# A change to a kernel

A Trainium2 kernel in raw Bass. Each change is traced through the code before it is run; then its result is given, and at the end why.

## The inputs

From the reference program:

~~~python
kernel_name = 'mk_seq_preln_d1_jaxref_r8_62a4be'
~~~

The reference program's inputs, by name, type and shape:

~~~text
L0_attn_hidden_states: float32 [8, 512, 128]
L0_attn_Wq: float32 [128, 1024]
L0_attn_Wk: float32 [128, 1024]
L0_attn_Wv: float32 [128, 1024]
L0_attn_Wo: float32 [1024, 128]
L0_attn_rel_bias: float32 [32, 16]
L0_ffn_keys: float32 [16, 128]
L0_ffn_w1: float32 [16, 512, 128]
L0_ffn_b1: float32 [16, 512]
L0_ffn_w2: float32 [16, 128, 512]
L0_ffn_b2: float32 [16, 128]
L0_ffn_rw: float32 [16, 128]
L0_ffn_rb: float32 [16]
~~~

## The kernel

This version passes the check below. Parts that the changes do not touch are left out, as marked.

~~~python
from contextlib import ExitStack
import concourse.bass as bass
from concourse import mybir
F32 = mybir.dt.float32
F32R = mybir.dt.float32r
BF16 = mybir.dt.bfloat16
U32 = mybir.dt.uint32
I32 = mybir.dt.int32
ALU = mybir.AluOpType
ACT = mybir.ActivationFunctionType
AX = mybir.AxisListType
P = 128
DH = 64
TC = 4
TOP = 4
EPS = 1e-5
BIG = 3.0e38
def layer_kernel(nc, x, wq, wk, wv, wo, rel_bias, onehot, ident, expert_no, before_tok, region, home_row, pad,
                 block_no, upto, seg_row, par_step, experts, b2, keys_t, rw_t, rb, out):
    T, D = x.shape
    S = TC * P
    NB = T // S
    LAST = NB - 1
    NCH = T // P
    H = wq.shape[1] // DH
    NPR = H // 2
    NE = rb.shape[1]
    F = experts.shape[2] * P // (P + D + 1)
    FC = F // P
    NBUCKET = rel_bias.shape[0]
    ROLL = 2 * S
    STRIP = S + (TC - 1) * P
    NEAR = 3 * P
    FAR = (STRIP - NEAR) // 2
    VW = 2 * P
# ... lines 36 to 41 stand in the diff
    UN = 8
    NBLK = (T * TOP + NE * (BLK - 1)) // BLK
    NTAB = -(-NBLK // UN) * UN
# ... lines 45 to 50 left out
    LAG = 2
    BCH = 512 // BLK
    W2, B1, B2 = F, 2 * F, 2 * F + FC
    EW = B2 + D
    CH_D = TC // 2
# ... lines 56 to 59 left out
    with ExitStack() as ctx:
        def sb(name, shape, dt=F32, stack=ctx):
            return stack.enter_context(nc.sbuf_tensor(name, shape, dt))
        def sem(name):
            return ctx.enter_context(nc.semaphore(name))
        x_all = sb("x_all", [P, NCH, D])
        idn = sb("idn", [P, P])
# ... lines 67 to 70 left out
        rstd = sb("rstd", [P, 2, TC])
        xt = sb("xt", [P, S])
        keys_sb = sb("keys_sb", [P, NE])
        rw_sb = sb("rw_sb", [P, NE])
        keys2 = sb("keys2", [P, NE])
        rk = sb("rk", [P, NE])
        lrow = sb("lrow", [P, NE])
        lconst = sb("lconst", [P, NE])
        ones = sb("ones", [P, P])
# ... lines 80 to 108 left out
        free = sb("free", [P, TC, NE])
        slotf = sb("slotf", [P, TC, TOP])
# ... lines 111 to 117 stand in the diff
        params = shared[:, 0:NE * EW]
        attn = ctx.enter_context(ExitStack())
        xn = xt[:].rearrange("p (c d) -> p c d", c=TC)
        xnt_hi = sb("xnt_hi", [P, S], F32R, attn)
        xnt_lo = sb("xnt_lo", [P, S], F32R, attn)
        w_hi = [sb(f"w{n}_hi", [P, H * DH], F32R, attn)[:] for n in "kqv"]
        w_lo = [sb(f"w{n}_lo", [P, H * DH], F32R, attn)[:] for n in "kqv"]
        wo_sb = sb("wo_sb", [P, NPR, D], stack=attn)
        rb_sb = sb("rb_sb", [NBUCKET, H], stack=attn)
        k_hi, k_lo = sb("k_hi", [P, 2, S], F32R, attn), sb("k_lo", [P, 2, S], F32R, attn)
        q_hi, q_lo = sb("q_hi", [P, 2, S], F32R, attn), sb("q_lo", [P, 2, S], F32R, attn)
        v_sb = sb("v_sb", [P, 2, TC, VW], stack=attn)
# ... lines 130 to 145 stand in the diff
        banks = [ctx.enter_context(nc.psum_tensor(f"bank{n}", [P, 512], F32)) for n in range(8)]
        ps_s, ps_t, ps_a, ps_o = banks[0:4], banks[4:6], banks[6], banks[7]
        ld_x0, ld_x1, ld_x, ld_c, ld_w = sem("ld_x0"), sem("ld_x1"), sem("ld_x"), sem("ld_c"), [sem(f"ld_w{n}") for n in "kqv"]
        ld_wo, roll_st, ld_strip = sem("ld_wo"), sem("roll_st"), [sem(f"ld_strip{g}") for g in range(H // TC)]
        ld_r, one_rdy, bf_rdy = sem("ld_r"), sem("one_rdy"), sem("bf_rdy")
        w_hi_rdy, w_lo_rdy = sem("w_hi_rdy"), sem("w_lo_rdy")
        roll_mm, roll_cp = sem("roll_mm"), sem("roll_cp")
        far_mm, far_cp, far_rdy, far_late = sem("far_mm"), sem("far_cp"), sem("far_rdy"), sem("far_late")
        half_rdy = sem("half_rdy")
        st_rdy, mv_rdy, ve_rdy, rstd_rdy, xn_rdy = (sem(n) for n in ("st_rdy", "mv_rdy", "ve_rdy", "rstd_rdy", "xn_rdy"))
        xt_rdy, xhi_rdy, xlo_rdy = sem("xt_rdy"), sem("xhi_rdy"), sem("xlo_rdy")
        k_rdy, q_rdy, v_rdy = sem("k_rdy"), sem("q_rdy"), sem("v_rdy")
        khi_rdy, klo_rdy, qhi_rdy, qlo_rdy, v_cp = (sem(n) for n in ("khi_rdy", "klo_rdy", "qhi_rdy", "qlo_rdy", "v_cp"))
# ... lines 159 to 165 stand in the diff
            "xt2_rdy", "xcp_rdy", "l_rdy", "lg_rdy", "top_rdy", "idx_rdy"))
        diff_rdy, idxf_rdy, ev_rdy, es_rdy, ei_rdy, wt_rdy = (sem(n) for n in (
            "diff_rdy", "idxf_rdy", "ev_rdy", "es_rdy", "ei_rdy", "wt_rdy"))
        pick_rdy, mask_rdy, rank_rdy, free_rdy, carry_rdy, sel_rdy, slotf_rdy, slot_rdy = (sem(n) for n in (
            "pick_rdy", "mask_rdy", "rank_rdy", "free_rdy", "carry_rdy", "sel_rdy", "slotf_rdy", "slot_rdy"))
        copy_rdy, sent = sem("copy_rdy"), [sem("sent_even"), sem("sent_odd")]
        ld_ex, tab, at_rdy = sem("ld_ex"), sem("tab"), sem("at_rdy")
        def far_strips(a, first, end):
            return strips[:, first:end, a * (FAR + NEAR):a * (FAR + NEAR) + FAR]
        def far_bias(a, first, end):
            return far_sb[:, a, first:end].unsqueeze(2).broadcast_to([P, end - first, FAR])
        def pair_after(b, i, k):
            return divmod(b * NPR + i + k, NPR)
        def before(b, i, k):
            return divmod(b * NPR + i - k, NPR)
# ... lines 181 to 187 stand in the diff
                    step(b, i)
            drain()
        def exists(b):
            return b >= 0
        def goes_on(b):
            return b <= LAST
# ... lines 194 to 200 left out
        def route_pe(pe, n, stage_no):
            to = route_bank(n)
            if stage_no == 0:
                pe.wait_ge(xn2, (n + 1) * TC)
                for c in range(TC):
                    mm = pe.transpose(to[:, c * P:(c + 1) * P], copies[:, c, 0, 0:D], idn[:])
                mm.then_inc(xt2_rdy, 1)
            elif stage_no == 1:
                pe.wait_ge(xcp_rdy, n + 1)
                for c in range(TC):
                    mm = pe.matmul(to[:, c * NE:(c + 1) * NE], xt[:, c * P:(c + 1) * P], rk[:], start=True, stop=True)
                mm.then_inc(l_rdy, 1)
            else:
                pe.wait_ge(mask_rdy, n + 1)
                pe.matmul(to[:, 0:TC * NE], before_bf[:], mask[:].rearrange("p c e -> p (c e)"),
                          start=True, stop=False, skip_group_check=True)
                for c in range(TC):
                    mm = pe.matmul(to[:, (c + 1) * NE:(TC + 1) * NE], ones_bf[:],
                                   mask[:, c:c + 1, :].broadcast_to([P, TC - c, NE]),
                                   start=False, stop=True, skip_group_check=True)
                mm.then_inc(rank_rdy, 1)
        SCATTERS = TC * TOP
        SENT = SCATTERS // 2 * 16
        def route_pool(pool, n, stage_no):
# ... lines 225 to 268 left out
        def route_dve(dve, n, stage_no):
# ... lines 270 to 309 left out
            elif stage_no == 12:
                dve.wait_ge(ei_rdy, n + 1)
                dve.tensor_tensor(wt[:, bass.ds(n * TC, TC), :], ev[:], einv[:].unsqueeze(2).broadcast_to([P, TC, TOP]),
                                  ALU.mult).then_inc(wt_rdy, 1)
            elif stage_no == 13:
                dve.wait_ge(rank_rdy, n + 1)
                dve.tensor_tensor(free[:], route_bank(n)[:, 0:TC * NE].rearrange("p (c e) -> p c e", e=NE),
                                  carry[:].unsqueeze(1).broadcast_to([P, TC, NE]), ALU.add).then_inc(free_rdy, 1)
# ... lines 318 to 324 stand in the diff
                dve.wait_ge(sel_rdy, n + 1)
                dve.tensor_reduce(slotf[:], picked[:], AX.X, ALU.add).then_inc(slotf_rdy, 1)
            else:
                dve.wait_ge(slotf_rdy, n + 1)
                dve.tensor_copy(slot[:], slotf[:].rearrange("p c k -> p (c k)")).then_inc(slot_rdy, 1)
                dve.wait_ge(carry_rdy, n + 1)
        ROUTE_STAGES = 17
        def early_table(dve, stage_no):
# ... lines 333 to 355 left out
            elif stage_no == 4:
                dve.wait_ge(tab, 8)
                dve.tensor_scalar(par_at[:, 0:EARLY], eob[:], float(NE - 1), float(EW), ALU.min, ALU.mult).then_inc(at_rdy, 1)
                dve.tensor_tensor(past, past, jump16[:].unsqueeze(1).broadcast_to([1, EARLY, NE]), ALU.mult).then_inc(tab, 1)
            else:
                dve.wait_ge(tab, 9)
                dve.tensor_reduce(hops16[:], past, AX.X, ALU.add).then_inc(tab, 1)
                dve.wait_ge(tab, 10)
# ... lines 364 to 379 stand in the diff
        def _(sp):
            sp.dma_start(rb_sb[:], rel_bias).then_inc(ld_c, 16)
            sp.dma_start(onehot_sb, onehot.rearrange("n (a m) -> n a m", a=2)).then_inc(ld_c, 16)
            sp.dma_start(x_all[:, 0:TC, :], x[0:S].rearrange("(n p) d -> p n d", p=P)).then_inc(ld_x0, 16)
            sp.dma_start(idn[:], ident).then_inc(ld_c, 16)
            for n, w in enumerate((wk, wq, wv)):
                sp.dma_start(stage[n], w).then_inc(ld_w[n], 16)
# ... lines 387 to 393 left out
            def load_expert(e):
                sp.dma_start(params[:, e * EW:e * EW + B2], experts[e]).then_inc(ld_ex, 16)
                sp.dma_start(params[:, e * EW + B2:(e + 1) * EW], b2[e:e + 1, :].broadcast_to([P, D])).then_inc(ld_ex, 16)
            load_strips(0)
            sp.dma_start(x_all[:, TC:2 * TC, :], x[S:2 * S].rearrange("(n p) d -> p n d", p=P)).then_inc(ld_x1, 16)
            for to, src in ((keys_sb, keys_t), (rw_sb, rw_t), (lrow, rb.broadcast_to([P, NE])), (eno, expert_no), (before_sb, before_tok),
# ... lines 400 to 402 left out
                sp.dma_start(to[:], src).then_inc(ld_r, 16)
            load_strips(1)
# ... lines 405 to 421 stand in the diff
            pool.memset(ones[:], 1.0).then_inc(one_rdy, 1)
            pool.memset(ones_bf[:], 1.0).then_inc(one_rdy, 1)
            pool.wait_ge(half_rdy, 1)
            def rsqrt(n):
                pool.wait_ge(ve_rdy, n + 1)
                pool.tensor_tensor(rstd[:, 0], var_eps[:, 0], minus_half[:], ALU.pow).then_inc(rstd_rdy, 1)
            def normalise_probs(b, i, v):
                pool.wait_ge(rinv_rdy, b * VISITS + i * TC + v + 1)
                pool.nop(nofuse=True)
                for hh in range(2):
                    tile = prob[:, v, hh, :]
                    pool.tensor_scalar(tile, tile, rinv[:, 2 * v + hh:2 * v + hh + 1], 1.0, ALU.mult, ALU.mult)\
                        .then_inc(norm_rdy, 1)
            def step(b, i):
                for v in range(TC):
                    normalise_probs(b, i, v)
                    if (i, v) == (1, 0) and b < LAST:
                        rsqrt(b + 1)
# ... lines 440 to 445 stand in the diff
                pool.tensor_copy(far_strips(a, H // 2, H), far_bias(a, H // 2, H)).then_inc(far_late, 1)
            pool.wait_ge(ld_r, LD_R)
            run_steps(step, lambda: None)
        @block.scalar
# ... lines 450 to 456 stand in the diff
            def queries_hi(b, i, bank):
                act.wait_ge(q_rdy, b * NPR + i + 1)
                act.activation(q_hi[:, i % 2, :], bank[:], ACT.Copy).then_inc(qhi_rdy, 1)
            def values(b, i, bank):
                act.wait_ge(v_rdy, b * NPR + i + 1)
                act.activation(v_sb[:, i // 2 % 2, 2 * (i % 2):2 * (i % 2) + 2, :].rearrange("p c d -> p (c d)"), bank[:],
                               ACT.Copy).then_inc(v_cp, 1)
            def exps(b, i, v, hh):
                n = 2 * v + hh
# ... lines 466 to 518 stand in the diff
            weights_hi(0)
            weights_hi(1)
            act.wait_ge(far_mm, 1)
            act.activation(far_sb, ps_t[1][:, 0:2 * H].rearrange("p (a h) -> p a h", a=2), ACT.Copy).then_inc(far_cp, 1)
            tokens_hi(0)
            for a in range(2):
                act.wait_ge(roll_mm, a + 1)
                act.activation(roll_sb[:, a, :], ps_s[a][0:H, :], ACT.Copy).then_inc(roll_cp, 1)
            weights_hi(2)
            act.wait_ge(far_cp, 1)
            act.activation(far_strips(0, 0, H // 2), far_bias(0, 0, H // 2), ACT.Copy).then_inc(far_rdy, 1)
            keys_hi(0, 0, ps_s[2])
            queries_hi(0, 0, ps_o)
            run_steps(step, drain)
        @block.vector
# ... lines 534 to 540 stand in the diff
            def queries_lo(b, i, bank):
                dve.wait_ge(qhi_rdy, b * NPR + i + 1)
# ... lines 543 to 550 stand in the diff
                    if i % (TC // 2) == 0:
                        dve.wait_ge(ld_strip[2 * i // TC], 16)
                    if i == NPR // 2:
                        dve.wait_ge(far_late, 2)
                    dve.nop(nofuse=True)
                dve.tensor_tensor_reduce(prob[:, v, hh, :], score_bank(v, hh)[:], strips[:, 2 * i + hh, v * P:v * P + S],
                                         -1.0, BIG, ALU.add, ALU.min, nmax[:, n:n + 1]).then_inc(neg_rdy, 1)
# ... lines 558 to 570 stand in the diff
                    dve.wait_ge(ld_r, LD_R)
                    dve.tensor_copy(before_bf[:], before_sb).then_inc(bf_rdy, 1)
                    dve.tensor_tensor(keys2[:], keys_sb[:], keys_sb[:], ALU.mult).then_inc(k2_rdy, 1)
# ... lines 574 to 591 stand in the diff
                    if i == 0:
                        for stage_no in range(3):
                            moments_of(dve, b + 1, 0, stage_no, st_rdy, mv_rdy, ve_rdy)
                    if i == 5:
                        normalise(dve, b + 1, 0, xn, rstd_rdy, xn_rdy)
                if exists(b - 1):
                    for stage_no in ROUTE_DVE.get(i, ()):
                        route_dve(dve, b - 1, stage_no)
                if b == LAST:
# ... lines 601 to 638 stand in the diff
                moments_of(dve, 0, 0, stage_no, st_rdy, mv_rdy, ve_rdy)
            normalise(dve, 0, 0, xn, rstd_rdy, xn_rdy)
            def weights_lo(n):
                dve.wait_ge(w_hi_rdy, n + 1)
                dve.tensor_tensor(w_lo[n], stage[n], w_hi[n].bitcast(F32), ALU.subtract).then_inc(w_lo_rdy, 1)
# ... lines 644 to 649 left out
            dve.tensor_copy(far_strips(1, 0, H // 2), far_bias(1, 0, H // 2)).then_inc(far_rdy, 1)
            weights_lo(2)
            dve.wait_ge(far_rdy, 2)
            run_steps(step, drain)
        @block.tensor
        def _(pe):
# ... lines 656 to 662 stand in the diff
                pe.matmul(to, a_hi, b_lo, start=False, stop=False)
                return pe.matmul(to, a_hi, b_hi, start=False, stop=True)
            def project_k(i, bank):
                cols = slice(i * P, (i + 1) * P)
                three(bank[:], w_hi[0][:, cols], w_lo[0][:, cols], xnt_hi[:], xnt_lo[:]).then_inc(k_rdy, 1)
# ... lines 668 to 670 left out
            def project_v(i, bank):
                cols = slice(i // 2 * VW, (i // 2 + 1) * VW)
                for a in range(2):
                    c = 2 * (i % 2) + a
                    tok = slice(c * P, (c + 1) * P)
                    mm = three(bank[:, a * VW:(a + 1) * VW], xnt_hi[:, tok], xnt_lo[:, tok],
                               w_hi[2][:, cols], w_lo[2][:, cols])
                mm.then_inc(v_rdy, 1)
            def scores(b, i, v):
                done = b * CHUNKS + TILES * i + 2 * v - 2
                if done > 0:
                    pe.wait_ge(neg_rdy, done)
                if v == 0:
                    pe.wait_ge(klo_rdy, b * NPR + i + 1)
                    pe.wait_ge(qlo_rdy, b * NPR + i + 1)
                terms = ((q_lo, k_hi), (q_hi, k_lo), (q_hi, k_hi))
                for m, (q, k) in enumerate(terms):
                    for hh in range(2):
                        rows = slice(DH * hh, DH * hh + DH)
                        mm = pe.matmul(score_bank(v, hh)[:], q[rows, i % 2, v * P:(v + 1) * P], k[rows, i % 2, :],
                                       start=(m == 0), stop=(m == 2))
# ... lines 692 to 757 stand in the diff
                if exists(one[0]):
                    weights_t(*one, 2)
                if n == 0:
# ... lines 761 to 767 stand in the diff
                if exists(two[0]):
                    project_out(*two)
                if exists(one[0]):
                    weights_t(*one, 3)
# ... lines 772 to 808 stand in the diff
            for a, m in ((0, 0), (1, ROLL // 2 - 1)):
                mm = pe.matmul(ps_t[1][:, a * H:(a + 1) * H], onehot_sb[:, a, m:m + 1].broadcast_to([NBUCKET, P]), rb_sb[:],
                               start=True, stop=True)
            mm.then_inc(far_mm, 1)
            tokens_t(0)
# ... lines 814 to 820 stand in the diff
            pe.wait_ge(far_cp, 1)
            run_steps(step, drain)
        phase.close()
        attn.close()
# ... lines 825 to 864 left out
        def run_blocks(eng, step, drain, regs=None, table=None, rest=None):
# ... lines 866 to 898 left out
        def _(sp):
# ... lines 900 to 914 left out
            def step(m, j):
                if isinstance(m, int) and m == UN:
                    load_table()
                if isinstance(m, int) and m == PADS:
                    fill_up()
                if not isinstance(m, int) or m >= UN:
                    sp.wait_ge(xbt_rdy, m - UN + 1)
                    sp.wait_ge(home_rdy, m - UN + 1)
                row = sp.snap(rows[LAG + j], min_val=0, max_val=NE * REGION)
                sp.dma_start(xb[:, j], xs_dram[bass.ds(row, BLK), :].rearrange("(p c) d -> p c d", c=BC)).then_inc(ld_xb[j], 16)
# ... lines 925 to 950 left out
        def _(pool):
            route_pool(pool, LAST, "rstd")
            route_pool(pool, LAST, "copy")
            def step(m, j):
                pool.wait_ge(home_rdy, m + 1)
                pool.wait_ge(yb_rdy, m + 1)
                pool.nop(nofuse=True)
                for c in range(BC):
                    pool.indirect_dma_start(y_dram, bass.IndirectOffsetOnAxis(ap=home[:, j, c:c + 1], axis=0), yb[:, j, c, :],
                                            None, bounds_check=TOP * T - 1, oob_is_err=False).then_inc(y_sent[j], 16)
                if isinstance(m, int):
                    for q in TAIL_POOL.get(m, ()):
                        route_pool(pool, LAST, q)
            run_blocks(pool, step, lambda: None)
            for n in range(NB):
                here = x_all[:, n * TC + CH_D:(n + 1) * TC, :]
# ... lines 967 to 972 left out
        def _(act):
# ... lines 974 to 976 left out
            at = [act.alloc_register(f"a_at{j}") for j in range(LAG + UN)]
# ... lines 978 to 990 left out
            def step(m, j):
                turned_hi(m, j)
                weights_hi(m, j)
                if isinstance(m, int) and m in TAIL_ACT:
                    route_act(act, LAST, TAIL_ACT[m])
                if starts(m, 1):
                    gelu(m - 1, j - 1)
# ... lines 998 to 1007 left out
        def _(dve):
# ... lines 1009 to 1059 left out
            at = [dve.alloc_register(f"v_at{j}") for j in range(LAG + UN)]
# ... lines 1061 to 1078 left out
            def step(m, j):
                if not isinstance(m, int) or m >= UN:
                    dve.wait_ge(y_sent[j], (m - j) * (BC * 16 // UN))
                turned_lo(m, j)
                weights_lo(m, j)
                if isinstance(m, int):
                    for stage_no in TAIL_DVE.get(m, ()):
                        route_dve(dve, LAST, stage_no)
                    if m in TAIL_TABLE:
                        table(TAIL_TABLE[m])
                if starts(m, LAG):
                    finish(m - LAG, j - LAG)
# ... lines 1091 to 1096 left out
            for n in range(NB):
                for k in range(TOP):
                    dve.wait_ge(ld_y[n % YB][k], 16 * (n // YB + 1))
                    for c in range(CH_D):
                        if k:
                            dve.wait_ge(sum_d, n * SUM_D + (k - 1) * CH_D + c + 1)
                        here = x_all[:, n * TC + c, :]
# ... lines 1104 to 1106 left out
        def _(pe):
            pe.wait_ge(ld_ex, LD_EX)
            pe.wait_ge(at_rdy, 2)
            at = [pe.alloc_register(f"p_at{j}") for j in range(LAG + UN)]
            def turn(m, q):
# ... lines 1112 to 1115 left out
                for c in range(BC):
                    mm = pe.transpose(ps_xt[:, c * P:(c + 1) * P], xb[:, j, c, 0:D], idn[:])
                mm.then_inc(xbt_rdy, 1)
            def hidden(m, q):
# ... lines 1120 to 1124 left out
                for f in range(FC):
# ... lines 1126 to 1128 left out
                    mm = pe.matmul(to, w1_hi[:, q % 2, units], hi, start=False, stop=True)
# ... lines 1130 to 1141 left out
            def step(m, j):
                turn(m, j)
                if isinstance(m, int) and m in TAIL_PE:
                    if TAIL_PE[m] == 2:
                        pe.wait_ge(lg_rdy, NB)
                    route_pe(pe, LAST, TAIL_PE[m])
                if starts(m, 1):
                    hidden(m - 1, j - 1)
                if starts(m, LAG):
                    second(m - LAG, j - LAG)
# ... lines 1152 to 1158 left out
def kernel(**inputs):
# ... lines 1160 to 1165 left out
    B, S, D = hs.shape
    NBUCKET, H = a["L0_attn_rel_bias"].shape
    E, F, _ = a["L0_ffn_w1"].shape
# ... lines 1169 to 1207 left out
~~~

## The check

Each version is built for the chip and then run in the instruction-level simulator with its race detector on. The run must end, and the outputs must be finite and agree with the reference within bounds. A version can fail by a data race, a semaphore race, a deadlock, NaN or inf, wrong values, a read of memory that it has not written, or a refusal by the build. The simulator fills memory that was never written with NaN and refuses most reads of bytes that still belong to an earlier tile.

## Change 1, to the kernel above

~~~diff
--- before.py
+++ after.py
@@ -36,6 +36,7 @@
     TILES = 2 * TC
     CHUNKS = NPR * TILES
     VISITS = NPR * TC
+    BK = P // TC
     BC = 2
     BLK = BC * P
     REGION = T + BLK
@@ -111,7 +112,7 @@
         slot = sb("slot", [P, TC * TOP], I32)
         copies = sb("copies", [P, TC, 2, D + 1])
         PROBS = 2 * TC * S
-        AHEAD = max(0, NE * EW - (H - 2) * STRIP)
+        AHEAD = max(0, NE * EW - (H - 1) * STRIP)
         shared = sb("shared", [P, AHEAD + H * STRIP + PROBS])
         strips = shared[:, AHEAD:AHEAD + H * STRIP].rearrange("p (h m) -> p h m", h=H)
         prob = shared[:, AHEAD + H * STRIP:].rearrange("p (c h s) -> p c h s", c=TC, h=2)
@@ -130,16 +131,20 @@
         nmax = sb("nmax", [P, TILES], stack=attn)
         rsum = sb("rsum", [P, TILES], stack=attn)
         rinv = sb("rinv", [P, TILES], stack=attn)
-        probt = sb("probt", [P, 2, TC, S], stack=attn)
+        turned = sb("turned", [P, 2, TC, TC, 2, BK], stack=attn)
+        pt_d = sb("pt_d", [P, 2, TC, TC, 2, BK], stack=attn)
+        pt_e = sb("pt_e", [P, 2, TC, 2 * P], stack=attn)
         ctxt = sb("ctxt", [P, S], stack=attn)
         late = sb("late", [P, P + 2 * H], stack=attn)
-        stage = [probt[:, n // 2, n % 2 * 2:n % 2 * 2 + 2, :].rearrange("p a m -> p (a m)") for n in range(3)]
+        stage = [turned[:, n].rearrange("p k j h r -> p (k j h r)") for n in range(2)]
+        stage.append(pt_e[:].rearrange("p h j q -> p (h j q)")[:, 0:H * DH])
         scratch = shared[:, AHEAD + H * STRIP:]
         onehot_sb = scratch[0:NBUCKET, 0:ROLL].rearrange("p (a m) -> p a m", a=2)
         roll_sb = scratch[0:H, ROLL:2 * ROLL].rearrange("p (a m) -> p a m", a=2)
         before_sb = late[:, 0:P]
         far_sb = late[:, P:P + 2 * H].rearrange("p (a h) -> p a h", a=2)
         roll_dram = nc.dram_tensor("roll_dram", [H, ROLL], F32, kind="Internal").ap()
+        pt_dram = nc.dram_tensor("pt_dram", [2, 2, P, TC, TC * 2 * BK], F32, kind="Internal").ap()
         xs_dram = nc.dram_tensor("xs_dram", [NE * REGION + BLK, D + 1], F32, kind="Internal").ap()
         y_dram = nc.dram_tensor("y_dram", [TOP * T, D], F32, kind="Internal").ap()
         y_rows = y_dram.rearrange("(n p k c) d -> n p k c d", p=P, k=TOP, c=TC)
@@ -159,7 +164,8 @@
         s_rdy, neg_rdy, exp_rdy, rinv_rdy, norm_rdy = (sem(n) for n in
                                                        ("s_rdy", "neg_rdy", "exp_rdy", "rinv_rdy", "norm_rdy"))
         t_rdy, pt_act, pt_dve = sem("t_rdy"), sem("pt_act"), sem("pt_dve")
-        c_rdy, c_cp, o_rdy, o_cp, ot_rdy, res_rdy = (sem(n) for n in ("c_rdy", "c_cp", "o_rdy", "o_cp", "ot_rdy", "res_rdy"))
+        tr_rdy, pt_wr, pt_rd = sem("tr_rdy"), [sem(f"pt_wr{v}") for v in range(2)], [sem(f"pt_rd{v}") for v in range(2)]
+        c_rdy, c_cp, o_rdy, res_rdy = (sem(n) for n in ("c_rdy", "c_cp", "o_rdy", "res_rdy"))
         k2_rdy, kk_rdy, rk_rdy, lc_rdy = sem("k2_rdy"), sem("kk_rdy"), sem("rk_rdy"), sem("lc_rdy")
         st2, mv2, ve2, rstd2, xn2 = (sem(n) for n in ("st2", "mv2", "ve2", "rstd2", "xn2"))
         xt2_rdy, xcp_rdy, l_rdy, lg_rdy, top_rdy, idx_rdy = (sem(n) for n in (
@@ -181,7 +187,7 @@
         def score_bank(v, hh):
             return ps_s[(2 * v + hh) % 4]
         def route_bank(n):
-            return ps_a if n == LAST else ps_t[0]
+            return ps_a if n == LAST else ps_t[1]
         def run_steps(step, drain):
             for b in range(NB):
                 for i in range(NPR):
@@ -318,7 +324,7 @@
             elif stage_no == 14:
                 dve.wait_ge(free_rdy, n + 1)
                 dve.tensor_tensor(carry[:], route_bank(n)[:, TC * NE:(TC + 1) * NE], carry[:], ALU.add).then_inc(carry_rdy, 1)
-                dve.wait_ge(mask_rdy, n + 1)
+                dve.wait_ge(pick_rdy, n + 1)
                 dve.tensor_tensor(picked[:], picked[:], free[:].unsqueeze(2).broadcast_to([P, TC, TOP, NE]),
                                   ALU.mult).then_inc(sel_rdy, 1)
             elif stage_no == 15:
@@ -364,16 +370,20 @@
                 dve.scalar_tensor_tensor(row_at[:, 0:EARLY], blkno_sb[:, 0:EARLY], float(BLK), hops16[:], ALU.mult, ALU.add)\
                     .then_inc(at_rdy, 1)
         EARLY_TABLE = {5: (0, 1), 6: (2, 3), 7: (4, 5)}
-        ROUTE_DVE = {1: (0, 1, 2), 2: (3,), 4: (5, 6, 7, 8, 9), 5: (10, 11, 12)}
-        ROUTE_DVE_MID = {3: (4,), 4: (13, 14, 15, 16)}
+        ROUTE_DVE = {2: (0, 1, 2), 3: (3,), 4: (5, 6, 7, 8, 9), 5: (15, 16), 6: (10, 11, 12)}
+        ROUTE_DVE_FIRST = {4: (4,), 5: (13, 14)}
         ROUTE_PE = {3: 0}
         ROUTE_PE_MID = {3: 1, 4: 2}
         ROUTE_ACT = {3: 0, 5: 1}
-        ROUTE_POOL = {(2, 0): ("rstd",), (3, 0): ("copy",)}
+        ROUTE_POOL = {(2, 0): ("rstd",), (3, 1): ("copy",)}
         SCATTER_AT = 5 * TC + 1
-        for q in range(SCATTERS):
-            g = SCATTER_AT + q * (VISITS - SCATTER_AT) // SCATTERS
-            ROUTE_POOL[g // TC, g % TC] = ROUTE_POOL.get((g // TC, g % TC), ()) + (q,)
+        def scatters_at(b, i, v):
+            here = i * TC + v - SCATTER_AT
+            for n, at in ((b - 2, here + VISITS), (b - 1, here)):
+                span = VISITS - SCATTER_AT if n == LAST - 1 else VISITS - SCATTER_AT + TC + 2
+                if exists(n) and 0 <= at < span:
+                    for q in range(at * SCATTERS // span, (at + 1) * SCATTERS // span):
+                        yield n, q
         phase = ctx.enter_context(ExitStack())
         block = phase.enter_context(nc.Block())
         @block.sync
@@ -405,17 +415,36 @@
             sp.dma_start(wo_sb[:], wo.rearrange("(n p) d -> p n d", p=P)).then_inc(ld_wo, 16)
             for g in range(2, H // TC):
                 load_strips(g)
-            for n in range(2, NB):
-                sp.dma_start(x_all[:, n * TC:(n + 1) * TC, :],
-                             x[n * S:(n + 1) * S].rearrange("(n p) d -> p n d", p=P)).then_inc(ld_x, 16)
+            def turn_weights(b, i):
+                n = b * NPR + i
+                for v in range(2):
+                    sp.wait_ge(tr_rdy, 4 * n + 2 * v + 2)
+                    if n >= 2:
+                        sp.wait_ge(pt_rd[v], 16 * (n - 1))
+                    for a in range(TC):
+                        sp.dma_start(pt_dram[n % 2, v].rearrange("(k c) a e -> a c k e", k=TC)[a],
+                                     turned[a * BK:(a + 1) * BK, v].rearrange("c k j h r -> c k (j h r)")).then_inc(pt_wr[v], 16)
+                if n:
+                    sp.wait_ge(c_rdy, n)
+                for v in range(2):
+                    sp.wait_ge(pt_wr[v], 64 * (n + 1))
+                    sp.dma_start(pt_d[:, v].rearrange("p a j h r -> p (a j h r)"),
+                                 pt_dram[n % 2, v].rearrange("p a e -> p (a e)")).then_inc(pt_rd[v], 16)
             free_to = [AHEAD + 2 * STRIP * (i + 1) for i in range(NPR)]
-            e = 0
-            for i in range(NPR):
-                sp.wait_ge(neg_rdy, LAST * CHUNKS + (i + 1) * TILES)
-                while e < NE and (e + 1) * EW <= free_to[i]:
-                    load_expert(e)
-                    e += 1
-            assert e == NE
+            loaded = [0]
+            def step(b, i):
+                turn_weights(b, i)
+                n = b * NPR + i + 1
+                if 2 <= n < NB:
+                    sp.dma_start(x_all[:, n * TC:(n + 1) * TC, :],
+                                 x[n * S:(n + 1) * S].rearrange("(n p) d -> p n d", p=P)).then_inc(ld_x, 16)
+                if b == LAST:
+                    sp.wait_ge(neg_rdy, LAST * CHUNKS + (i + 1) * TILES)
+                    while loaded[0] < NE and (loaded[0] + 1) * EW <= free_to[i]:
+                        load_expert(loaded[0])
+                        loaded[0] += 1
+            run_steps(step, lambda: None)
+            assert loaded[0] == NE
         @block.gpsimd
         def _(pool):
             pool.memset(minus_half[:], -0.5).then_inc(half_rdy, 1)
@@ -440,6 +469,8 @@
                     if exists(b - 1):
                         for stage_no in ROUTE_POOL.get((i, v), ()):
                             route_pool(pool, b - 1, stage_no)
+                    for n, q in scatters_at(b, i, v):
+                        route_pool(pool, n, q)
             rsqrt(0)
             pool.wait_ge(far_cp, 1)
             for a in range(2):
@@ -450,7 +481,7 @@
         def _(act):
             def tokens_hi(n):
                 act.wait_ge(xt_rdy, n + 1)
-                act.activation(xnt_hi[:], ps_t[0][:], ACT.Copy).then_inc(xhi_rdy, 1)
+                act.activation(xnt_hi[:], ps_t[1][:], ACT.Copy).then_inc(xhi_rdy, 1)
             def keys_hi(b, i, bank):
                 act.wait_ge(k_rdy, b * NPR + i + 1)
                 act.activation(k_hi[:, i % 2, :], bank[:], ACT.Copy).then_inc(khi_rdy, 1)
@@ -466,53 +497,47 @@
                 act.wait_ge(neg_rdy, b * CHUNKS + TILES * i + n + 1)
                 act.activation(prob[:, v, hh, :], prob[:, v, hh, :], ACT.Exp,
                                bias=nmax[:, n:n + 1], scale=-1.0, accum_out=rsum[:, n:n + 1]).then_inc(exp_rdy, 1)
-            def weights_t(b, i, v):
-                act.wait_ge(t_rdy, b * CHUNKS + TILES * i + 2 * v + 2)
-                act.activation(probt[:, 1, :, v * P:(v + 1) * P], ps_t[1][:].rearrange("p (j q) -> p j q", j=TC), ACT.Copy)\
+            def weights_t(b, i, v, hh):
+                act.wait_ge(t_rdy, (b * NPR + i) * 4 + 2 * (v - 2) + hh + 1)
+                act.activation(pt_e[:, hh, :, (v - 2) * P:(v - 1) * P], ps_t[hh][:].rearrange("p (j q) -> p j q", j=TC), ACT.Copy)\
                     .then_inc(pt_act, 1)
             def context(b, i):
                 act.wait_ge(c_rdy, b * NPR + i + 1)
                 act.activation(ctxt[:, ::-1], ps_a[:], ACT.Copy).then_inc(c_cp, 1)
-            def outputs_t(b):
-                act.wait_ge(o_rdy, b + 1)
-                act.activation(xt[:], ps_o[:], ACT.Copy).then_inc(o_cp, 1)
             def step(b, i):
-                one, up, later = before(b, i, 1), pair_after(b, i, 1), pair_after(b, i, 2)
+                one, two, up = before(b, i, 1), before(b, i, 2), pair_after(b, i, 1)
+                if i == NPR - 1 and b < LAST:
+                    tokens_hi(b + 1)
+                if exists(two[0]):
+                    context(*two)
                 exps(b, i, 0, 0)
                 exps(b, i, 0, 1)
                 if exists(one[0]):
-                    weights_t(*one, 2)
+                    weights_t(*one, 2, 0)
                 if (b, i) == (0, 0):
-                    keys_hi(0, 1, ps_a)
                     values(0, 0, ps_t[1])
                 if goes_on(up[0]):
                     values(*up, ps_a)
-                if i == 1 and exists(b - 1):
-                    outputs_t(b - 1)
                 exps(b, i, 1, 0)
+                if exists(one[0]):
+                    weights_t(*one, 3, 0)
+                exps(b, i, 1, 1)
                 if goes_on(up[0]):
                     queries_hi(*up, ps_a)
+                    keys_hi(*up, ps_t[0])
                 if exists(one[0]):
-                    weights_t(*one, 3)
-                exps(b, i, 1, 1)
-                if i == 6 and b < LAST:
-                    tokens_hi(b + 1)
+                    weights_t(*one, 3, 1)
                 if i in ROUTE_ACT and exists(b - 1):
                     route_act(act, b - 1, ROUTE_ACT[i])
                 for v in (2, 3):
                     for hh in range(2):
                         exps(b, i, v, hh)
-                if exists(one[0]):
-                    context(*one)
-                weights_t(b, i, 0)
-                if goes_on(later[0]):
-                    keys_hi(*later, ps_a)
-                weights_t(b, i, 1)
             def drain():
-                weights_t(LAST, NPR - 1, 2)
-                weights_t(LAST, NPR - 1, 3)
+                context(LAST, NPR - 2)
+                weights_t(LAST, NPR - 1, 2, 0)
+                weights_t(LAST, NPR - 1, 3, 0)
+                weights_t(LAST, NPR - 1, 3, 1)
                 context(LAST, NPR - 1)
-                outputs_t(LAST)
             def weights_hi(n):
                 act.wait_ge(ld_w[n], 16)
                 act.activation(w_hi[n], stage[n], ACT.Copy).then_inc(w_hi_rdy, 1)
@@ -534,7 +559,7 @@
         def _(dve):
             def tokens_lo(n):
                 dve.wait_ge(xhi_rdy, n + 1)
-                dve.tensor_tensor(xnt_lo[:], ps_t[0][:], xnt_hi[:].bitcast(F32), ALU.subtract).then_inc(xlo_rdy, 1)
+                dve.tensor_tensor(xnt_lo[:], ps_t[1][:], xnt_hi[:].bitcast(F32), ALU.subtract).then_inc(xlo_rdy, 1)
             def keys_lo(b, i, bank):
                 dve.wait_ge(khi_rdy, b * NPR + i + 1)
                 dve.tensor_tensor(k_lo[:, i % 2, :], bank[:], k_hi[:, i % 2, :].bitcast(F32), ALU.subtract).then_inc(klo_rdy, 1)
@@ -543,8 +568,8 @@
                 dve.tensor_tensor(q_lo[:, i % 2, :], bank[:], q_hi[:, i % 2, :].bitcast(F32), ALU.subtract).then_inc(qlo_rdy, 1)
             def scores(b, i, v, hh):
                 n = 2 * v + hh
-                if hh == 0 and (b, i) != (0, 0):
-                    dve.wait_ge(t_rdy, b * CHUNKS + TILES * (i - 1) + n + 2)
+                if v >= 2 and hh == 0 and (b, i) != (0, 0):
+                    dve.wait_ge(t_rdy, (b * NPR + i - 1) * 4 + 2 * (v - 2) + 2)
                 dve.wait_ge(s_rdy, b * CHUNKS + TILES * i + n + 1)
                 dve.nop(nofuse=True)
                 if b == 0 and n == 0:
@@ -558,13 +583,24 @@
             def reciprocal(b, i, v):
                 dve.wait_ge(exp_rdy, b * CHUNKS + TILES * i + 2 * v + 2)
                 dve.reciprocal(rinv[:, 2 * v:2 * v + 2], rsum[:, 2 * v:2 * v + 2]).then_inc(rinv_rdy, 1)
-            def weights_t(b, i, v):
-                dve.wait_ge(t_rdy, b * CHUNKS + TILES * i + 2 * v + 1)
-                dve.tensor_copy(probt[:, 0, :, v * P:(v + 1) * P], ps_t[0][:].rearrange("p (j q) -> p j q", j=TC))\
+            def weights_t(b, i, v, hh):
+                dve.wait_ge(t_rdy, (b * NPR + i) * 4 + 2 * (v - 2) + hh + 1)
+                dve.tensor_copy(pt_e[:, hh, :, (v - 2) * P:(v - 1) * P], ps_t[hh][:].rearrange("p (j q) -> p j q", j=TC))\
                     .then_inc(pt_dve, 1)
+            def turn_blocks(b, i, v):
+                if later_turn(b, i):
+                    dve.wait_ge(pt_wr[v], 64 * (b * NPR + i))
+                for hh in range(2):
+                    dve.wait_ge(norm_rdy, b * CHUNKS + TILES * i + 2 * v + hh + 1)
+                    if hh == 0:
+                        dve.nop(nofuse=True)
+                    dve.transpose(turned[:, v, :, :, hh, :].rearrange("p k j r -> p j k r"),
+                                  prob[:, v, hh, :].rearrange("p (j k c) -> p j k c", k=TC, c=BK)).then_inc(tr_rdy, 1)
+            def later_turn(b, i):
+                return b * NPR + i > 0
             def residual(b):
-                dve.wait_ge(ot_rdy, b + 1)
-                dve.tensor_tensor(x_all[:, bass.ds(b * TC, TC), :], ps_t[0][:].rearrange("p (c d) -> p c d", c=TC),
+                dve.wait_ge(o_rdy, b + 1)
+                dve.tensor_tensor(x_all[:, bass.ds(b * TC, TC), :], ps_o[:].rearrange("p (c d) -> p c d", c=TC),
                                   x_all[:, bass.ds(b * TC, TC), :], ALU.add).then_inc(res_rdy, 1)
             def routing_constants(part):
                 if part == 0:
@@ -574,18 +610,22 @@
                     dve.scalar_tensor_tensor(rk[:], keys_sb[:], 2.0, rw_sb[:], ALU.mult, ALU.add).then_inc(rk_rdy, 1)
                 else:
                     dve.wait_ge(kk_rdy, 1)
-                    dve.tensor_tensor(lconst[:], lrow[:], ps_t[0][:, 0:NE], ALU.subtract).then_inc(lc_rdy, 1)
+                    dve.tensor_tensor(lconst[:], lrow[:], ps_t[1][:, 0:NE], ALU.subtract).then_inc(lc_rdy, 1)
+            def first(b, i):
+                if i == NPR - 1 and b < LAST:
+                    tokens_lo(b + 1)
+                if (b, i) == (0, 2):
+                    routing_constants(1)
+                if exists(b - 1):
+                    for stage_no in ROUTE_DVE_FIRST.get(i, ()):
+                        route_dve(dve, b - 1, stage_no)
             def extras(b, i):
                 if i == 1 and exists(b - 1):
                     residual(b - 1)
-                if i == 6 and b < LAST:
-                    tokens_lo(b + 1)
                 if b == 0:
                     if i == 0:
                         routing_constants(0)
                         dve.wait_ge(ld_x1, 16)
-                    if i == 2:
-                        routing_constants(1)
                     if i == NPR - 1:
                         dve.wait_ge(ld_x, 16 * (NB - 2))
                 if b < LAST:
@@ -601,38 +641,30 @@
                     for stage_no in EARLY_TABLE.get(i, ()):
                         early_table(dve, stage_no)
             def step(b, i):
-                one, up, later = before(b, i, 1), pair_after(b, i, 1), pair_after(b, i, 2)
+                one, up = before(b, i, 1), pair_after(b, i, 1)
+                first(b, i)
                 scores(b, i, 0, 0)
                 scores(b, i, 0, 1)
+                scores(b, i, 1, 0)
+                scores(b, i, 1, 1)
+                reciprocal(b, i, 0)
                 if exists(one[0]):
-                    weights_t(*one, 2)
-                if (b, i) == (0, 0):
-                    keys_lo(0, 1, ps_a)
-                scores(b, i, 1, 0)
-                reciprocal(b, i, 0)
-                scores(b, i, 1, 1)
-                if exists(one[0]):
-                    weights_t(*one, 3)
+                    weights_t(*one, 2, 1)
+                extras(b, i)
+                turn_blocks(b, i, 0)
+                reciprocal(b, i, 1)
                 if goes_on(up[0]):
                     queries_lo(*up, ps_a)
+                    keys_lo(*up, ps_t[0])
                 scores(b, i, 2, 0)
-                reciprocal(b, i, 1)
                 scores(b, i, 2, 1)
+                turn_blocks(b, i, 1)
                 scores(b, i, 3, 0)
                 scores(b, i, 3, 1)
                 reciprocal(b, i, 2)
-                extras(b, i)
-                weights_t(b, i, 0)
                 reciprocal(b, i, 3)
-                if exists(b - 1):
-                    for stage_no in ROUTE_DVE_MID.get(i, ()):
-                        route_dve(dve, b - 1, stage_no)
-                weights_t(b, i, 1)
-                if goes_on(later[0]):
-                    keys_lo(*later, ps_a)
             def drain():
-                weights_t(LAST, NPR - 1, 2)
-                weights_t(LAST, NPR - 1, 3)
+                weights_t(LAST, NPR - 1, 2, 1)
                 residual(LAST)
             dve.wait_ge(ld_x0, 16)
             for stage_no in range(3):
@@ -656,7 +688,7 @@
             def tokens_t(n):
                 pe.wait_ge(xn_rdy, (n + 1) * TC)
                 for c in range(TC):
-                    mm = pe.transpose(ps_t[0][:, c * P:(c + 1) * P], xn[:, c, :], idn[:])
+                    mm = pe.transpose(ps_t[1][:, c * P:(c + 1) * P], xn[:, c, :], idn[:])
                 mm.then_inc(xt_rdy, 1)
             def three(to, a_hi, a_lo, b_hi, b_lo):
                 pe.matmul(to, a_lo, b_hi, start=True, stop=False)
@@ -692,66 +724,74 @@
                         if m == 2:
                             mm.then_inc(s_rdy, 1)
             def weights_t(b, i, v):
+                n = b * NPR + i
                 for hh in range(2):
                     pe.wait_ge(norm_rdy, b * CHUNKS + TILES * i + 2 * v + hh + 1)
-                    if (b, i, v) != (0, 0, 0):
-                        pe.wait_ge(pt_act if hh else pt_dve, b * VISITS + i * TC + v)
-                    elif hh:
-                        pe.wait_ge(v_cp, 1)
+                    if v == 3 and hh == 0:
+                        pe.wait_ge(pt_act, 3 * n + 1)
+                    elif v == 3:
+                        pe.wait_ge(pt_dve, n + 1)
+                    elif hh == 0:
+                        pe.wait_ge(klo_rdy, min(n + 2, NB * NPR))
+                    else:
+                        aside_taken(b, i)
                     for j in range(TC):
                         mm = pe.transpose(ps_t[hh][:, j * P:(j + 1) * P], prob[:, v, hh, j * P:(j + 1) * P], idn[:])
                     mm.then_inc(t_rdy, 1)
             def weigh(b, i):
-                pe.wait_ge(pt_dve, b * VISITS + i * TC + TC)
-                pe.wait_ge(pt_act, b * VISITS + i * TC + TC)
+                n = b * NPR + i
+                pe.wait_ge(pt_act, 3 * n + 3)
+                pe.wait_ge(pt_dve, n + 1)
                 for j in range(TC):
                     for hh in range(2):
                         col = (i % 2) * P + DH * hh
-                        mm = pe.matmul(ps_a[DH * hh:DH * hh + DH, :], v_sb[:, i // 2 % 2, j, col:col + DH],
-                                       probt[:, hh, j, :], start=(j == 0), stop=(j == TC - 1))
+                        pe.matmul(ps_a[DH * hh:DH * hh + DH, 2 * P:4 * P], v_sb[:, i // 2 % 2, j, col:col + DH],
+                                  pt_e[:, hh, j, :], start=(j == 0), stop=(j == TC - 1))
+                for v in range(2):
+                    pe.wait_ge(pt_rd[v], 16 * (n + 1))
+                for j in range(TC):
+                    for hh in range(2):
+                        col = (i % 2) * P + DH * hh
+                        mm = pe.matmul(ps_a[DH * hh:DH * hh + DH, 0:2 * P], v_sb[:, i // 2 % 2, j, col:col + DH],
+                                       pt_d[:, :, :, j, hh, :].rearrange("p v a r -> p (v a) r"),
+                                       start=(j == 0), stop=(j == TC - 1))
                 mm.then_inc(c_rdy, 1)
             def project_out(b, i):
                 pe.wait_ge(c_cp, b * NPR + i + 1)
                 if i == 0 and exists(b - 1):
-                    pe.wait_ge(o_cp, b)
-                mm = pe.matmul(ps_o[:], wo_sb[:, i, :], ctxt[:], start=(i == 0), stop=(i == NPR - 1))
+                    pe.wait_ge(res_rdy, b)
+                for c in range(TC):
+                    mm = pe.matmul(ps_o[:, c * D:(c + 1) * D], ctxt[:, c * P:(c + 1) * P], wo_sb[:, i, :],
+                                   start=(i == 0), stop=(i == NPR - 1))
                 if i == NPR - 1:
                     mm.then_inc(o_rdy, 1)
-            def outputs_back(b):
-                pe.wait_ge(o_cp, b + 1)
-                for c in range(TC):
-                    mm = pe.transpose(ps_t[0][:, c * P:(c + 1) * P], xt[:, c * P:(c + 1) * P], idn[:])
-                mm.then_inc(ot_rdy, 1)
             def aside(b, i):
-                n = b * NPR + i
-                if i == 1 and exists(b - 1):
-                    pe.wait_ge(pt_dve, n * TC)
-                    outputs_back(b - 1)
-                if (b, i) == (0, 2):
-                    pe.wait_ge(pt_dve, n * TC)
+                if i in ROUTE_PE and exists(b - 1):
+                    pe.wait_ge(pt_act, 3 * (b * NPR + i))
+                    route_pe(pe, b - 1, ROUTE_PE[i])
+            def aside_mid(b, i):
+                if (b, i) == (0, 1):
                     pe.wait_ge(one_rdy, 2)
                     pe.wait_ge(k2_rdy, 1)
-                    pe.matmul(ps_t[0][:, 0:NE], ones[:], keys2[:], start=True, stop=True).then_inc(kk_rdy, 1)
-                if i in ROUTE_PE and exists(b - 1):
-                    pe.wait_ge(pt_dve, n * TC)
-                    route_pe(pe, b - 1, ROUTE_PE[i])
+                    pe.matmul(ps_t[1][:, 0:NE], ones[:], keys2[:], start=True, stop=True).then_inc(kk_rdy, 1)
+                if i in ROUTE_PE_MID and exists(b - 1):
+                    route_pe(pe, b - 1, ROUTE_PE_MID[i])
                 if i == 6 and b < LAST:
-                    pe.wait_ge(pt_dve, n * TC)
                     tokens_t(b + 1)
             def aside_taken(b, i):
-                if i == 1 and exists(b - 1):
-                    pe.wait_ge(res_rdy, b)
-                if (b, i) == (0, 2):
+                if (b, i) == (0, 1):
                     pe.wait_ge(rk_rdy, 1)
                     pe.wait_ge(bf_rdy, 1)
                     pe.wait_ge(lc_rdy, 1)
-                if i in ROUTE_PE and exists(b - 1):
-                    pe.wait_ge(xcp_rdy, b)
+                if i in ROUTE_PE_MID and exists(b - 1):
+                    if ROUTE_PE_MID[i] == 1:
+                        pe.wait_ge(lg_rdy, b)
+                    else:
+                        pe.wait_ge(carry_rdy, b)
                 if i == 6 and b < LAST:
                     pe.wait_ge(xlo_rdy, b + 2)
             def step(b, i):
-                one, two = before(b, i, 1), before(b, i, 2)
-                up, later = pair_after(b, i, 1), pair_after(b, i, 2)
+                one, two, up = before(b, i, 1), before(b, i, 2), pair_after(b, i, 1)
                 n = b * NPR + i
                 scores(b, i, 0)
                 scores(b, i, 1)
@@ -761,7 +801,8 @@
                     pe.wait_ge(w_lo_rdy, 3)
                     project_v(0, ps_t[1])
                 if goes_on(up[0]):
-                    pe.wait_ge(klo_rdy, n + 2)
+                    if exists(two[0]):
+                        pe.wait_ge(c_cp, n - 1)
                     project_v(up[1], ps_a)
                 if n == 2:
                     pe.wait_ge(ld_wo, 16)
@@ -772,37 +813,25 @@
                 if goes_on(up[0]):
                     pe.wait_ge(v_cp, n + 2)
                     project_q(up[1], ps_a)
+                    if exists(one[0]):
+                        pe.wait_ge(pt_act, 3 * n - 1)
+                    project_k(up[1], ps_t[0])
                 aside(b, i)
                 scores(b, i, 2)
                 scores(b, i, 3)
                 if exists(one[0]):
                     if goes_on(up[0]):
                         pe.wait_ge(qlo_rdy, n + 2)
+                    else:
+                        pe.wait_ge(c_cp, n - 1)
                     weigh(*one)
-                aside_taken(b, i)
-                weights_t(b, i, 0)
-                if goes_on(later[0]):
-                    if exists(one[0]):
-                        pe.wait_ge(c_cp, n)
-                    else:
-                        pe.wait_ge(qlo_rdy, n + 2)
-                    project_k(later[1], ps_a)
-                if i in ROUTE_PE_MID and exists(b - 1):
-                    pe.wait_ge(pt_dve, n * TC + 1)
-                    route_pe(pe, b - 1, ROUTE_PE_MID[i])
-                    if ROUTE_PE_MID[i] == 1:
-                        pe.wait_ge(lg_rdy, b)
-                    else:
-                        pe.wait_ge(carry_rdy, b)
-                weights_t(b, i, 1)
+                aside_mid(b, i)
             def drain():
                 weights_t(LAST, NPR - 1, 2)
                 project_out(LAST, NPR - 2)
                 weights_t(LAST, NPR - 1, 3)
                 weigh(LAST, NPR - 1)
                 project_out(LAST, NPR - 1)
-                pe.wait_ge(pt_dve, NB * VISITS)
-                outputs_back(LAST)
             pe.wait_ge(ld_c, 48)
             for a in range(2):
                 pe.matmul(ps_s[a][0:H, :], rb_sb[:], onehot_sb[:, a, :], start=True, stop=True).then_inc(roll_mm, 1)
@@ -814,7 +843,6 @@
             pe.wait_ge(xlo_rdy, 1)
             pe.wait_ge(w_lo_rdy, 1)
             project_k(0, ps_s[2])
-            project_k(1, ps_a)
             pe.wait_ge(w_lo_rdy, 2)
             project_q(0, ps_o)
             pe.wait_ge(roll_cp, 2)
~~~

### Trace

1. The diff in order:
   - `BK = P // TC` (32) is added, and `AHEAD` uses `H - 1`.
   - SBUF: `probt` goes. `turned`, `pt_d` and `pt_e` arrive, and `stage` moves onto `turned` and `pt_e`. DRAM: `pt_dram`.
   - Semaphores: `tr_rdy`, `pt_wr`, `pt_rd` in; `o_cp`, `ot_rdy` out.
   - `route_bank` becomes `ps_t[1]`. Stage 14 waits on `pick_rdy`. The route tables move, and scatters come from `scatters_at`.
   - SP: `turn_weights`, later x loads, expert loads inside `step`.
   - ACT and DVE: new copies into `pt_e`, DVE 32×32 transposes, `residual` reading `ps_o`.
   - PE: `weights_t` for v = 2, 3 only, `weigh` in two halves, `project_out` in four column slices of `ps_o`, asides moved to `ps_t[1]`.

2. Sizes. The stage tables and the `i == 6` lines fit NPR = 8, H = 16, with D = 128 from the slices of `xt`. `turned[:, n]` holds 4·4·2·32 = 1024 floats, which is H·DH. `pt_e` has 2048, of which the first 1024 serve `stage[2]`. The three new buffers take 6144 floats against 4096 for `probt`, and `AHEAD` may shrink by 896. Other buffers are left out, so no total can be formed. At i = 7 `free_to` is `AHEAD + H*STRIP`, at least NE·EW, so `assert loaded[0] == NE` holds.

3. Is the layout through DRAM right? Blockwise, `turned[32a+c, v, k, j, hh, r] = prob[32a+r, v, hh, 128j+32k+c]`. The four DMAs write `pt_dram[32k+c, a, (j h r)]`, each from partitions 32a..32a+31, with partition in dim 0. `pt_d[p, v, a, j, h, r]` is then key 128j+p, query 128v+32a+r. `pt_d[:, :, :, j, hh, :]` with `(v a) r` gives 256 query columns in order (v stride 1024 = 4·256). This matches `ps_a` columns 0:256; v = 2, 3 in `pt_e` match 256:512.

4. Reuse of these buffers, pair n. `turned` is rewritten after `pt_wr[v] >= 64*n`, all four DMAs of each earlier pair. `pt_dram[n % 2]` is rewritten after `pt_rd[v] >= 16*(n-1)`, so pair n−2 has been read. `pt_d` is reloaded after `c_rdy >= n`, so `weigh` of pair n−1 is finished. The load waits `64*(n+1)`, a full count, with no later increment of the same semaphore in flight. At n = 0, 1, 2 the values are 64, 128, 192 and 16, 32, 48. These close.

5. `ps_t` banks. Per pair ACT makes three copies, (2,0), (3,0), (3,1), and DVE one, (2,1). PE before (3,0) waits `pt_act` 3n'+1, and before (3,1) `pt_dve` n'+1. `project_k(up, ps_t[0])` at step n waits `pt_act` 3n−1, the (3,0) copy of pair n−1. The next (2,0) waits `klo_rdy` n'+2, after `keys_lo` has read the bank. For `ps_t[1]`, `weigh` waits `pt_act` 3n+3 before later use, and `aside_taken` covers kk, routing and tokens through `lc_rdy`, `lg_rdy`, `carry_rdy`, `xlo_rdy`. No open access was found.

6. `prob` slots. For v = 0, 1 the reader is DVE itself in `turn_blocks`, after `norm_rdy`, and its next write waits for `s_rdy`, which PE raises only after `neg_rdy` counts that DVE raised behind those transposes; for v = 2, 3 `scores` waits `t_rdy` of the previous pair, 4(n−1)+2 or +4. `stage[2]` is read by `weights_lo(2)`; PE waits `w_lo_rdy` 3 before any transpose that leads to a `pt_e` write. Closed.

7. Could DVE wait for ever at `turn_blocks(b, i, 0)`? It needs Pool's normalisation of visit 0, hence `reciprocal(b, i, 0)`, issued earlier, hence ACT's first two exps. ACT's `context(*two)` before them needs `weigh` of pair n−2, which PE issued in step n−1. That needs `pt_rd` of n−2, which SP issues after `c_rdy` n−2. No cycle. `residual` at i = 1 waits `o_rdy`, from `project_out(*two)` in the same PE step, ahead of DVE's later scores. Closed.

8. `weigh` accumulates two hh groups at once, but on partitions 0–63 and 64–127, different quadrants. Columns 256:512 finish all j before columns 0:256 start. The second `start=True` clears bits of the finished half, whose data stay. Harmless.

9. `project_out`, before: one matmul over `ps_o[:]`, started at i = 0 and accumulated to i = 7. Now:
   `pe.matmul(ps_o[:, c*D:(c+1)*D], ctxt[:, c*P:(c+1)*P], wo_sb[:, i, :], start=(i == 0), stop=(i == NPR - 1))` for c = 0..3.
   The product itself is right: ctxtᵀ·wo puts tokens on partitions, which `residual` reads directly. Does the accumulation survive four groups in one bank? `ps_o` is `banks[7]`, one 2 KiB bank, and all four outputs cover partitions 0–127. The Trainium skill's PSUM page states that a matmul that starts a group clears the written-bits of the whole bank over the quadrants it touches, not only its own columns, and leaves the data.

10. By hand, i = 0: c = 0 clears the bank and sets bits for columns 0:128. c = 1 clears all 512 and sets 128:256. c = 2 clears all and sets 256:384. c = 3 clears all and sets 384:512. Only the last 128 columns keep bits. At i = 1, `start=False`: c = 0, 1, 2 find clear bits and overwrite, setting them; c = 3 adds. For i = 2..7 all four add. Token tiles 0, 1 and 2 therefore hold the sum over pairs 1..7, with pair 0 lost; only tile 3 is whole.

11. Does anything restore it? Between i = 0 and i = 1 nothing else writes `ps_o`, and only TensorE instructions set these bits. The only wait added is `res_rdy` at i = 0, which orders the previous block's read. The same page says that two groups open at once in one bank and quadrant cannot both start this way, that the partial sum is replaced, and that no error is raised. The loss repeats in every block b, the first included.

12. The result reaches the output: `residual` adds `ps_o` to `x_all`, so three quarters of the tokens lack heads 0 and 1 of the attention output. Routing and the experts then run on these rows. All values are finite, since data in the bank were written. `route_pe` passes `skip_group_check=True`, so there is some check of groups; its rule is not visible, and a refusal by it is the competing outcome. By the written-bits alone the run ends with wrong numbers.

13. Remaining places. x loads: block n is issued at SP step n−1, and DVE waits for all at i = 7 of block 0, enough for NB up to about 8. Scatters: the guards on `slot` and `copies` are left out. DVE `pick_rdy` at stage 14 comes after stage 13's `rank_rdy`, which follows `mask_rdy`.

14. Weighing: the turning path, its semaphores and the banks hold where printed. The certain fault, on every schedule and in every block, is `start=(i == 0)` on four open column groups in `ps_o`, which drops pair 0 for token tiles 0–2. The forecast is a finished run with finite but wrong outputs; a refusal by the group check ranks second.

Verdict before the run: it gives wrong values (chance of passing: 4 in 100).

### Result

The version failed with a data race.

~~~text
PsumBankConflict: PSUM bank conflict (core 0): Activation READ(bank5) and the earlier PE WRITE(bank5) both use PSUM bank 5, partitions 0-31, and nothing orders them: the earlier instruction is PE instruction #8 and engine Activation is only synchronized with PE instructions through #4.
Prior Instruction I-8681 :  PE Matmult out=[dt.float32@bank5_set+384:[[512, 128], [1, 128]]] in=[dt.float32@idn_set:[[128, 128], [1, 128]], dt.float32@xt_set+384:[[512, 128], [1, 128]]] start_tensor_calc=True stop_tensor_calc=True is_transpose=True tile_size=(128, 128) tile_position=(0, 0)  update:S[xt_rdy]++1
Current Instruction I-2752 : ACT Activation wait:S[far_mm]>=1 out=[dt.float32@late_set+128:[[160, 128], [1, 32]]] in=[dt.float32@bank5_set:[[512, 128], [1, 32]], 0, 1, 0] func=ActivationFunctionType.Copy  update:S[far_cp]++1
~~~

## Trying a fix

Bank 5 is `ps_t[1]`. PE's far-bias matmuls fill its columns 0:2*H and raise `far_mm`; ACT instruction I-2752 copies them into `far_sb` after `far_mm` 1, which covers PE only through #4. The change moved `tokens_t` from `ps_t[0]` to `ps_t[1]`, so the four transposes of `tokens_t(0)`, I-8681 being the last (#8), may write while ACT reads. PE's `far_cp` wait stands only before `run_steps`. PE must wait for `far_cp` 1 before `tokens_t(0)`; ACT reaches that copy without needing tokens, so one line does. Other printed moves onto `ps_t[1]` have their waits. Steps 9 to 12 name a separate fault in `project_out`; it is mended too: zero products over all of `ps_o` open and close one group.

~~~diff
--- before.py
+++ after.py
@@ -761,9 +761,12 @@
                 if i == 0 and exists(b - 1):
                     pe.wait_ge(res_rdy, b)
+                zero = idn[0:P - 1, P - 1:P].broadcast_to([P - 1, P])
+                if i == 0:
+                    pe.matmul(ps_o[:], zero, ctxt[0:P - 1, :], start=True, stop=False)
                 for c in range(TC):
-                    mm = pe.matmul(ps_o[:, c * D:(c + 1) * D], ctxt[:, c * P:(c + 1) * P], wo_sb[:, i, :],
-                                   start=(i == 0), stop=(i == NPR - 1))
+                    pe.matmul(ps_o[:, c * D:(c + 1) * D], ctxt[:, c * P:(c + 1) * P], wo_sb[:, i, :],
+                              start=False, stop=False)
                 if i == NPR - 1:
-                    mm.then_inc(o_rdy, 1)
+                    pe.matmul(ps_o[:], zero, ctxt[0:P - 1, :], start=False, stop=True).then_inc(o_rdy, 1)
             def aside(b, i):
                 if i in ROUTE_PE and exists(b - 1):
@@ -840,4 +843,5 @@
                                start=True, stop=True)
             mm.then_inc(far_mm, 1)
+            pe.wait_ge(far_cp, 1)
             tokens_t(0)
             pe.wait_ge(xlo_rdy, 1)
~~~

ACT's read of bank 5 now ends before the first token transpose, and no cycle arises, since that copy needs only weights and `far_mm`. In `project_out` one start covers the bank and every slice adds onto zero, provided `ident` is the likely identity matrix, whose last column is zero on rows 0 to 126. No buffer or semaphore is added. Remaining risks are the unseen group check, that 127-row operand and the guards in left-out routing lines. Chance of passing: 62 in 100.

The patched version passed the check.

The pass confirms that `far_cp` before `tokens_t(0)` removes the reported race. It is a cure; PE gives up overlapping those transposes with ACT's copy. The far bias could instead use `ps_t[0]`, which in the printed lines is free until `project_k(up[1], ps_t[0])`. The `project_out` hunk, two added matmuls per block, was not tested alone; its zero operand rests on a guess that the left-out `ident` is the identity. The patched version was not run on a chip.

## Why change 1 failed

The Trainium skill's PSUM page states the rule: two engines that access one bank and quadrant at the same time collide, even in disjoint columns, and a colliding read mostly returns wrong data. Before the change the far bias and the tokens had different banks. Besides, the c = 0 transpose overwrites the 32 columns being copied. A chip would be harmed whenever the accesses overlap or the transpose comes first; not run.

The trace in hindsight. Step 5 went wrong. It walked `ps_t[1]` through the steps only and ended "No open access was found"; PE's prologue writes to that bank were never traced, though step 1 recorded that the asides moved to `ps_t[1]`. No step asked whether the bank is still being read when `tokens_t(0)` starts. Step 14's claim that the banks hold falls with it, and so do its forecast of a finished run and the verdict of wrong values: the race detector stopped the run in the prologue.

The fault of steps 9 to 11 agrees with the PSUM page's written-bits rule, but the run stopped earlier and no run isolates it. The patched version does not have it: one zero product with `start=True` covers all of `ps_o` once per block, and every slice adds with `start=False`. The refusal ranked second in step 14 was not what stopped the version.

To carry over. When a change moves a helper to another PSUM bank, list every writer and reader of that bank, including prologue calls and lines the diff leaves alone, and find what orders each two neighbouring accesses by different engines that share a quadrant.
